# Loading of the LSTM weight chunks: each chunk split into two half-width DMAs with a semaphore each, new pacing on the sync queue, and the consumers' waits adjusted

A Trainium2 kernel in raw Bass, reviewed for correctness before it was run.

## The reference

~~~python
import numpy as np
import jax
import jax.numpy as jnp
def _softmax(x, axis=-1):
    return jax.nn.softmax(x, axis=axis)
def _gelu(x):
    return jax.nn.gelu(x, approximate=True)
def _silu(x):
    return jax.nn.silu(x)
def _sigmoid(x):
    return jax.nn.sigmoid(x)
def _layernorm(x, axis=-1, eps=1e-05):
    m = jnp.mean(x, axis=axis, keepdims=True)
    v = jnp.var(x, axis=axis, keepdims=True)
    return (x - m) / jnp.sqrt(v + eps)
def _scatter_add(tgt, idx, src, axis=0):
    return tgt.at[idx].add(src)
def _segment_sum(src, seg, n):
    return jax.ops.segment_sum(src, seg, n)
kernel_name = 'mk_cond_resid_d2_seqx_r2_a05498'
def setup_inputs(seed: int=0):
    np.random.seed(seed)
    _w = jnp.asarray
    def _rec_inputs():
        import jax
        import jax.numpy as jnp
        _rk = jax.random.key(seed)
        x = -0.000125 + 0.9999 * jax.random.normal(jax.random.fold_in(_rk, 1), (32, 128, 512), jnp.float32)
        _lenS = 128 - jax.random.randint(jax.random.fold_in(_rk, 7), (32,), 0, max(1, 128 // 4) + 1, jnp.int32)
        _lenS2 = 128 - jax.random.randint(jax.random.fold_in(_rk, 8), (32,), 0, max(1, 128 // 4) + 1, jnp.int32)
        cond_1024 = -0.00493535 + 1.00056 * jax.random.normal(jax.random.fold_in(_rk, 11), (32, 512), jnp.float32)
        return (x, cond_1024)
    x, cond_1024 = _rec_inputs()
    def _L0_cond_setup():
        import jax, jax.numpy as jnp
        import numpy as np
        N, T, D, H = (64, 256, 512, 512)
        key = jax.random.key(seed)
        k1, k2, k3, k4 = jax.random.split(key, 4)
        x = jax.random.normal(k1, (N, T, D), dtype=jnp.float32)
        h0 = jax.random.normal(k2, (N, H), dtype=jnp.float32)
        Wx = jax.random.normal(k3, (D, H), dtype=jnp.float32) / np.sqrt(D)
        Wh = jax.random.normal(k4, (H, H), dtype=jnp.float32) / np.sqrt(H)
        b = jnp.zeros((H,), dtype=jnp.float32)
        return {'x': x, 'h0': h0, 'Wx': Wx, 'Wh': Wh, 'b': b}
    _L0_cond_all = _L0_cond_setup()
    _L0_cond_in = {k: v for k, v in _L0_cond_all.items() if k in ('Wx', 'Wh', 'b')}
    del _L0_cond_all
    def _L1_cond_setup():
        import jax, jax.numpy as jnp
        import numpy as np
        import math
        N, T, D, H = (64, 256, 512, 512)
        key = jax.random.key(seed)
        k1, k2, k3, k4 = jax.random.split(key, 4)
        x = jax.random.normal(k1, (N, T, D), dtype=jnp.float32)
        h0 = jax.random.normal(k2, (N, H), dtype=jnp.float32)
        Wx = jax.random.normal(k3, (D, 4 * H), dtype=jnp.float32) / math.sqrt(D)
        Wh = jax.random.normal(k4, (H, 4 * H), dtype=jnp.float32) / math.sqrt(H)
        b = jnp.zeros((4 * H,), dtype=jnp.float32)
        return {'x': x, 'h0': h0, 'Wx': Wx, 'Wh': Wh, 'b': b}
    _L1_cond_all = _L1_cond_setup()
    _L1_cond_in = {k: v for k, v in _L1_cond_all.items() if k in ('Wx', 'Wh', 'b')}
    del _L1_cond_all
    return {'x': x, 'cond_1024': cond_1024, 'L0_cond_Wx': _L0_cond_in['Wx'], 'L0_cond_Wh': _L0_cond_in['Wh'], 'L0_cond_b': _L0_cond_in['b'], 'L1_cond_Wx': _L1_cond_in['Wx'], 'L1_cond_Wh': _L1_cond_in['Wh'], 'L1_cond_b': _L1_cond_in['b']}
def reference(x, cond_1024, L0_cond_Wx, L0_cond_Wh, L0_cond_b, L1_cond_Wx, L1_cond_Wh, L1_cond_b):
    import jax
    import jax.numpy as jnp
    def _L0_cond_ref(x, h0, Wx, Wh, b):
        import jax, jax.numpy as jnp
        import numpy as np
        N, T, D, H = (64, 256, 512, 512)
        xW = jnp.einsum('ntd,dh->nth', x, Wx) + b
        xW_t = jnp.swapaxes(xW, 0, 1)
        def step(prev_h, xw):
            next_h = jnp.tanh(prev_h @ Wh + xw)
            return (next_h, next_h)
        _, h_t = jax.lax.scan(step, h0, xW_t)
        return jnp.swapaxes(h_t, 0, 1)
    def _L1_cond_ref(x, h0, Wx, Wh, b):
        import jax, jax.numpy as jnp
        import numpy as np
        import math
        N, T, D, H = (64, 256, 512, 512)
        Hdim = h0.shape[1]
        xW = jnp.einsum('ntd,dg->ntg', x, Wx) + b
        def step(carry, xw_t):
            prev_h, prev_c = carry
            a = xw_t + prev_h @ Wh
            i = jax.nn.sigmoid(a[:, :Hdim])
            f = jax.nn.sigmoid(a[:, Hdim:2 * Hdim])
            o = jax.nn.sigmoid(a[:, 2 * Hdim:3 * Hdim])
            g = jnp.tanh(a[:, 3 * Hdim:])
            next_c = f * prev_c + i * g
            next_h = o * jnp.tanh(next_c)
            return ((next_h, next_c), next_h)
        c0 = jnp.zeros_like(h0)
        _, hs = jax.lax.scan(step, (h0, c0), jnp.swapaxes(xW, 0, 1))
        return jnp.swapaxes(hs, 0, 1)
    x = x + _L0_cond_ref(x, cond_1024, L0_cond_Wx, L0_cond_Wh, L0_cond_b)
    x = x + _L1_cond_ref(x, cond_1024, L1_cond_Wx, L1_cond_Wh, L1_cond_b)
    return x
_drawn_inputs = setup_inputs
def setup_inputs(seed=0):
    import zlib
    import numpy as np
    out = dict(_drawn_inputs(seed))
    spreads = {'L0_cond_b': (0.0, 0.1), 'L1_cond_b': (0.0, 0.295)}
    factors = {}
    for name, (base, spread) in spreads.items():
        noise = np.random.default_rng([zlib.crc32(name.encode()), seed]).standard_normal(out[name].shape)
        drawn = base * np.exp(spread * noise) if base else spread * noise
        out[name] = jnp.asarray(drawn.astype(out[name].dtype))
    for name, factor in factors.items():
        out[name] = (out[name] * factor).astype(out[name].dtype)
    return out
~~~

## The kernel before

This version passed the check below.

Parts that the change does not touch are left out, as marked.

~~~python
from contextlib import ExitStack
import concourse.bass as bass
from concourse import mybir
ALU = mybir.AluOpType
ACT = mybir.ActivationFunctionType
F32 = mybir.dt.float32
F16 = mybir.dt.float16
BF16 = mybir.dt.bfloat16
I32 = mybir.dt.int32
P = 128
TG = 4
DMA = 16
LAG = 7
NX = 8
N0 = 2
S1 = 8
G1 = S1 // TG
S2 = 28
G2 = S2 // TG
S3 = 120
R0 = 16
RG = R0 // TG
RS = R0 + 2
def rnn_lstm_kernel(nc, x, h0, WxR, WhR, bR, WxL, WhL, bL, out):
    B, T, D = x.shape
    H = WhR.shape[0]
    J = H // P
    G = WhL.shape[1] // H
    GH = G * H
    GU = G * P
    NG = T // TG
    assert D == H and B * J == P and TG * B == P and J == TG and GU == 512 and B == 32
    ctx = ExitStack()
    with ctx:
        def sb(name, shape, dt=F32):
            return ctx.enter_context(nc.sbuf_tensor(name, shape, dt))
        def bank(name):
            return ctx.enter_context(nc.psum_tensor(name, [P, 512], F32))
        def sem(name):
            return ctx.enter_context(nc.semaphore(name))
        whl_raw = [sb(f"whl_raw{k}", [P, GH]) for k in range(J)]
        wxl_raw = [sb(f"wxl_raw{k}", [P, GH]) for k in range(J)]
        whl = [[sb(f"whl_hi{k}", [P, GH], F16) for k in range(J)], [sb(f"whl_lo{k}", [P, GH], F16) for k in range(J)]]
        wxl = [[sb(f"wxl_hi{k}", [P, GH], F16) for k in range(J)], [sb(f"wxl_lo{k}", [P, GH], F16) for k in range(J)]]
        wr_raw = [sb("whr_raw", [P, J * H]), sb("wxr_raw", [P, J * H])]
        wr = [[sb(f"whr_{part}", [P, J * H], F16) for part in ("hi", "lo")], [sb(f"wxr_{part}", [P, J * H], F16) for part in ("hi", "lo")]]
# ... lines 47 to 79 left out
        w_power = sb("w_power", [P, 2])
        w_inverse = sb("w_inverse", [P, 2])
        w_scale = sb("w_scale", [P, 2])
        g_bound = sb("g_bound", [P, NG])
        g_power = sb("g_power", [P, NG])
        table_first = sb("table_first", [P, 1])
        m_unscale = sb("m_unscale", [P, 1])
        m_scale = sb("m_scale", [P, 1])
        factors = sb("factors", [P, 6])
        g_products = sb("g_products", [P, 6, NG])
        g_inverses = sb("g_inverses", [P, 6, NG])
        r_peak = sb("r_peak", [P, 2])
        r_power = sb("r_power", [P, 2])
        r_inverse = sb("r_inverse", [P, 2])
        r_scale = sb("r_scale", [P, 2])
        unscale, unscale_r = g_products[:, 0, :], g_products[:, 3, :]
        g_scale, g_scale_r = g_inverses[:, 1:3, :], g_inverses[:, 4:6, :]
        OF_H, OF_X = 0, 1
        X_PEAK = 8
        R_PEAK = 8 + NG
        bias_rows_l, bias_rows_r, spread_j = pre_l[0:J, :], pre_r[0:J, :], gates[0:J, 0:P]
        yT.append(whl_raw[0][:, 0:TG * P].rearrange("p (k t b) -> p k t b", k=J, t=TG))
        y16 = [[whl_raw[3][:, (2 * part + i) * 2 * P:(2 * part + i + 1) * 2 * P].bitcast(F16).rearrange("p (k m) -> p k m", k=J)
                for i in range(2)] for part in (0, 1)]
        def t_halves(home):
            return [home[:, part * H * 2:(part + 1) * H * 2].bitcast(F16).rearrange("p (k n) -> p k n", k=2) for part in (0, 1)]
        tw = {n: t_halves(home) for n, home in zip((1, 2, 3, 4), (whl_raw[0], whl_raw[1], whl_raw[2], wr_raw[OF_X]))}
        yA = [wr_raw[OF_H][:, i * 8 * P:(i + 1) * 8 * P].rearrange("p (a k q b) -> p a k q b", a=8, k=2, q=2) for i in range(2)]
        yS = [[wxl_raw[0][:, (2 * part + i) * 448:(2 * part + i + 1) * 448].bitcast(F16) for i in range(2)] for part in (0, 1)]
        peak_row, peak_largest, peak_wide = wxl_raw[2][0:1, 0:4 * P], wxl_raw[2][0:1, 4 * P:4 * P + 4], wxl_raw[3][:, 0:4]
        HALF = 2 * P
        zeros, bias_diff, u2 = [wxl_raw[1][:, i * HALF:(i + 1) * HALF] for i in range(3)]
        in_21 = [wxl_raw[1][:, (3 + i) * HALF:(4 + i) * HALF] for i in range(2)]
        in_22 = [wxl_raw[1][:, (5 + i) * HALF:(6 + i) * HALF] for i in range(2)]
        ps_l = [bank(f"ps_l{i}") for i in range(4)]
        ps_pk = bank("ps_pk")
        ps_r = [bank("ps_r0"), bank("ps_r1")]
        s_h0 = sem("h0_loaded")
        s_wr = [sem("whr_loaded"), sem("wxr_loaded")]
        s_bias_r = sem("bias_r_loaded")
        s_bias_l = sem("bias_l_loaded")
        s_whl = [sem(f"whl_loaded{k}") for k in range(J)]
        s_wxl = [sem(f"wxl_loaded{k}") for k in range(J)]
        x_in = [sem(f"x_loaded{i}") for i in range(NX)]
        c_zero = sem("c_zeroed")
        spread_j_done = sem("spread_j_done")
        bias_mm = sem("bias_product")
        bias_done = sem("bias_spread")
        h0_turned = sem("h0_turned")
        w_peaked = [sem("whl_peaked"), sem("wxl_peaked")]
        ident_zero = sem("ident_zeroed")
        ident_done = sem("ident_done")
        ones_done = sem("ones_done")
        peaks_T = sem("peaks_turned")
        peaks_col = sem("peaks_of_columns")
        peaks_diag = sem("peaks_on_diagonal")
        peaks_all = sem("peaks_of_all_partitions")
        row_loaded = sem("peaks_in_a_row")
        row_reduced = sem("peaks_of_the_row")
        wide_loaded = sem("peaks_sent_to_all_partitions")
        w_step = [sem("whl_scale_step"), sem("wxl_scale_step")]
        w_high = [sem("whl_high"), sem("wxl_high")]
        w_split = [sem("whl_split"), sem("wxl_split")]
        x_turned = sem("x_turned")
        x_peaked = sem("x_peaked")
        scale_step = sem("scale_step")
        rnn_mm = sem("rnn_product")
        rnn_pre = sem("rnn_preactivation")
        rnn_h = sem("rnn_h")
        rnn_hT = sem("rnn_h_turned")
        r_peaked = sem("rnn_weights_peaked")
        r_step = sem("rnn_weight_scale_step")
        r_high = [sem("whr_high"), sem("wxr_high")]
        m_step = sem("mixed_scale_step")
        r_split = sem("rnn_weights_split")
        x16_high = sem("x16_high")
        x16_split = sem("x16_split")
        x_mm = sem("rnn_input_product")
        r16_out = sem("rnn_other_half_out")
        r16_sum = sem("rnn_other_half_with_bias")
        bias_r_zeros = sem("bias_r_zeros")
        r_seeded = sem("rnn_bias_in_place")
        rnn_hi = sem("rnn_hT_high")
        rnn_lo = sem("rnn_hT_low")
# ... lines 164 to 200 left out
        END = T + LAG
        EXCHANGE_R = 0
        EXCHANGE = {OF_H: 1, OF_X: 2}
        R_SCALE_AT = 3
        SCALE_AT = {OF_H: 5, OF_X: 9}
        BATCHES = [(G1, 2)] + [(g, 4) for g in range(4, NG, 4)]
        BY_PRODUCT = 3
        BATCH_AT = [10, 12] + [TG * g - 6 for g, _ in BATCHES[2:BY_PRODUCT]] + [TG * g - 7 for g, _ in BATCHES[BY_PRODUCT:]]
        PRODUCT_AT, TRANSFER_AT = BATCH_AT[:BY_PRODUCT], BATCH_AT[BY_PRODUCT:]
        EXCHANGE_BEHIND = {BATCHES[i][0] - 4: i for i in range(BY_PRODUCT, len(BATCHES))}
        TURN_X_AT = {2: 1, 4: 2}
        TURN_X_AT.update({4 * g - 4: g for g in range(3, NG)})
        PEAK_AT = {8: [2, 3], 9: [4], 10: [5], 11: [6, 7]}
        PEAK_AT.update({4 * g - 19: [g] for g in range(8, NG)})
        W_MAX_AT = {5: (OF_X, 0)}
        W_LOW_AT = {6: [(OF_H, 0)], 7: [(OF_H, 1), (OF_H, 2)], 8: [(OF_H, 3)], 10: [(OF_X, 0)], 11: [(OF_X, 1)], 12: [(OF_X, 2)], 13: [(OF_X, 3)]}
        R_LOW_AT = {14: OF_X, 15: OF_H}
        W_BOUND_AT = {0: [(OF_H, 0)], 1: [(OF_H, 1)], 3: [(OF_H, 2)], 4: [(OF_H, 3)], 6: [(OF_X, 1)], 7: [(OF_X, 2)], 8: [(OF_X, 3)]}
        W_HIGH_AT = {5: [(OF_H, 0)], 6: [(OF_H, 1)], 7: [(OF_H, 2), (OF_H, 3)], 10: [(OF_X, 0), (OF_X, 1)], 11: [(OF_X, 2)], 12: [(OF_X, 3)]}
        R_HIGH_AT = {11: OF_X, 13: OF_H}
        FIRST_PRODUCTS = 2
        LAST_PRODUCTS = 9
        STEP_0_AT = {2: [0], 3: [1], 4: [2], 5: [3]}
        Y_SCALE_AT = {6: 0, 8: 1}
        T_ORDER = (1, 3, 2, 4)
        T_MADE_AT = {15 + i: range(3 * i, min(3 * i + 3, 32)) for i in range(11)}
        T_HIGH_AT = {18: [(1, 0)], 20: [(1, 1)], 21: [(3, 0)], 22: [(3, 1)], 24: [(2, 0)], 25: [(2, 1)], 27: [(4, 0)], 28: [(4, 1)]}
        T_LOW_AT = {19: [(1, 0)], 21: [(1, 1)], 22: [(3, 0)], 23: [(3, 1)], 25: [(2, 0)], 26: [(2, 1)], 28: [(4, 0)], 29: [(4, 1)]}
        CONST_AT = 30
        W_STEPS = 5
        X_STEPS = 4
        R_STEPS = 6
        def exchange_x(i):
            return i + 3
        def group_scales(eng, g):
            eng.wait_ge(scale_step, X_STEPS * (batch_of(g) + 1))
        def y_turned(g):
            return yT[g if g < 3 else (g - 3) % 2]
# ... lines 239 to 241 left out
        IN_PAIRS = S2 + LAG - 1
        def pair_step(p):
            return S2 + 2 * p
        def gates_psum(s, half):
            if s < S3:
                return ps_l[s % 4][:, half * HALF:(half + 1) * HALF]
            return ps_l[(s - S2) // 2 % 2 * 2 + half][:, s % 2 * HALF:(s % 2 + 1) * HALF]
        def y_splits(s):
            return s // TG - G1 + 1 if s < S2 else G2 - G1 + (s - S2) // 2 + 1
        def batch_of(g):
            return 0 if g < 4 else g // 4
        def r_parts(halves, whole):
            rows = J // 2 * H
            dst, src = [v[:, rows:2 * rows].rearrange("p (k m n) -> p k m n", k=J // 2, m=2) for v in (halves, whole)]
            return [(halves[:, 0:rows], whole[:, 0:rows])] + [(dst[:, :, 1 - m, :], src[:, :, m, :]) for m in (0, 1)]
        def y_pair(v, t):
            return v.rearrange("p (a q b) -> p a q b", q=2, b=B)[:, :, t // 2, :]
        def y_pair_f32(g, t):
            return yA[g % 2][:, 1:8, :, t // 2, :].rearrange("p a k b -> p (a k) b")
        def t_block(n, chunk):
            rows = wxl_raw[chunk if n in (1, 3) else 2 + chunk]
            return rows[:, 0:GH // 2] if n in (1, 4) else rows[:, GH // 2:GH]
        raw = [whl_raw, wxl_raw]
        split = [whl, wxl]
        def wait(eng, s, value):
            if value > 0:
                eng.wait_ge(s, value)
        def group(step):
            return step // TG, step % TG
        def sliced_dram(t, first):
            v = t.rearrange("b t (j u) -> j b t u", j=J)
            return [v[j, :, first:first + TG, :] for j in range(J)]
        def chunk_rows(w, k):
            return w.rearrange("(p k) n -> k p n", k=J)[k]
        def by_chunk(v):
            return v.rearrange("p (l k) -> p k l", k=J)
        def quarter(j):
            return slice(j * B, (j + 1) * B)
        def input_product_done(eng, s):
            if s == 0:
                eng.wait_ge(lstm_mm, 1)
            elif s > 0:
                eng.wait_ge(xl_mm, s)
        def x_loaded(eng, g):
            eng.wait_ge(x_in[g % NX], DMA * J * (g // NX + 1))
        def store_last(eng, j):
            done = stored if j < 2 else stored_by_act
            eng.dma_start(sliced_dram(out, T - TG)[j][:, TG - 1, :], xb[(NG - 1) % NX][quarter(j), TG - 1, :]).then_inc(done, DMA)
        block = ctx.enter_context(nc.Block())
        def load_x(eng, g):
            for j, src in enumerate(sliced_dram(x, g * TG)):
                eng.dma_start(xb[g % NX][quarter(j), :, :], src).then_inc(x_in[g % NX], DMA)
        @block.sync
        def _(sp):
            def load_chunk(dst, w, k, loaded, behind):
                sp.wait_ge(behind, DMA)
                sp.dma_start(dst, chunk_rows(w, k)).then_inc(loaded, DMA)
            sp.dma_start(wr_raw[OF_X][:, :], WxR.rearrange("(p k) n -> p (k n)", k=J)).then_inc(s_wr[OF_X], DMA)
            sp.dma_start(wr_raw[OF_H][:, :], WhR.rearrange("(p k) n -> p (k n)", k=J)).then_inc(s_wr[OF_H], DMA)
            load_chunk(whl_raw[0][:, :], WhL, 0, s_whl[0], s_wr[OF_X])
            load_chunk(whl_raw[1][:, :], WhL, 1, s_whl[1], s_wr[OF_X])
            load_x(sp, 1)
            load_chunk(whl_raw[2][:, :], WhL, 2, s_whl[2], s_wr[OF_H])
            load_chunk(whl_raw[3][:, :], WhL, 3, s_whl[3], s_whl[0])
            load_x(sp, 2)
            load_chunk(wxl_raw[0][:, :], WxL, 0, s_wxl[0], s_whl[1])
            load_chunk(wxl_raw[1][:, :], WxL, 1, s_wxl[1], s_whl[2])
            load_chunk(wxl_raw[2][:, :], WxL, 2, s_wxl[2], s_whl[3])
            load_chunk(wxl_raw[3][:, :], WxL, 3, s_wxl[3], s_wxl[0])
            sp.wait_ge(s_wxl[2], DMA)
            load_x(sp, 3)
            for g in range(4, NX):
                load_x(sp, g)
            def peaks_to_row(i):
                first, count = BATCHES[i]
                sp.wait_ge(x_peaked, first + count - G1)
                if i == BY_PRODUCT:
                    sp.wait_ge(t_split, 8)
                wait(sp, row_reduced, i - BY_PRODUCT)
                sp.dma_start(peak_row,
                             peaks[:, X_PEAK + first:X_PEAK + first + count]).then_inc(row_loaded, DMA)
            def peaks_to_all(i):
                n = i - BY_PRODUCT
                sp.wait_ge(row_reduced, n + 1)
                wait(sp, scale_step, X_STEPS * (i - 1) + 1 if n > 0 else 0)
                sp.dma_start(peak_wide, peak_largest.unsqueeze(1).broadcast_to([1, P, 4])).then_inc(wide_loaded, DMA)
            for g in range(NG - 1):
                if g in EXCHANGE_BEHIND:
                    peaks_to_row(EXCHANGE_BEHIND[g])
                    peaks_to_all(EXCHANGE_BEHIND[g])
                sp.wait_ge(out_done, TG * (g + 1))
                for j, dst in enumerate(sliced_dram(out, g * TG)):
                    sp.dma_start(dst, xb[g % NX][quarter(j), :, :]).then_inc(stored, DMA)
                if g + NX < NG:
                    sp.wait_ge(stored, DMA * J * (g + 1))
                    load_x(sp, g + NX)
            sp.wait_ge(out_done, T - 1)
            for j, dst in enumerate(sliced_dram(out, T - TG)):
                sp.dma_start(dst[:, 0:TG - 1, :], xb[(NG - 1) % NX][quarter(j), 0:TG - 1, :]).then_inc(stored, DMA)
            sp.wait_ge(out_done, T)
            for j in (0, 1):
                store_last(sp, j)
            sp.wait_ge(stored, DMA * (J * (NG + 1) - 2))
            sp.wait_ge(stored_by_act, 2 * DMA)
        @block.gpsimd
        def _(pool):
            nc.gpsimd.memset(ident[:, :], 0.0).then_inc(ident_zero, 1)
            pool.wait_ge(ident_zero, 1)
            nc.gpsimd.affine_select(out=ident[:, :], in_=ident[:, :], compare_op=ALU.not_equal, fill=1.0, base=0,
                                    pattern=[[-1, P]], channel_multiplier=1).then_inc(ident_done, 1)
            nc.gpsimd.memset(ones[:, :], 1.0).then_inc(ones_done, 1)
            nc.gpsimd.memset(bias_r_0[:, P:2 * P], 0.0).then_inc(bias_r_zeros, 1)
            def add_out(s):
# ... lines 355 to 370 left out
            def t_piece(i):
# ... lines 372 to 375 left out
                if i % 8 == 0:
                    wait(pool, t_made, i)
                top, bottom = wxl_raw[chunk], wxl_raw[2 + chunk]
                left, right = slice(cols, cols + HALF), slice(GH // 2 + cols, GH // 2 + cols + HALF)
                dst, a, b = {1: (top[:, left], top[:, right], top[:, left]),
                             3: (top[:, right], bottom[:, right], top[:, right]),
                             2: (bottom[:, right], bottom[:, right], top[:, left]),
                             4: (bottom[:, left], bottom[:, left], bottom[:, right])}[n]
                nc.gpsimd.tensor_tensor(dst, a, b, ALU.subtract).then_inc(t_made, 1)
            def constants():
                pool.wait_ge(t_split, 4)
# ... lines 387 to 449 left out
        def _(act):
# ... lines 451 to 492 left out
                                     scale=g_scale[:, OF_X, g:g + 1]).then_inc(y_high, 1)
            def t_block_high(n, chunk):
                act.wait_ge(t_made, 8 * T_ORDER.index(n) + 4 * (chunk + 1))
                act.wait_ge(y_split, 1)
                if n == 4:
                    act.wait_ge(r_split, 6)
                    act.wait_ge(x_mm, R0)
                nc.scalar.activation(tw[n][0][:, chunk, :], t_block(n, chunk), ACT.Copy,
                                     scale=w_scale[:, OF_X:OF_X + 1]).then_inc(t_high, 1)
            def zero_first(p):
                s = pair_step(p)
                act.wait_ge(const_done, 2)
                act.wait_ge(lstm_pre, 2 * (s - 2))
                nc.scalar.activation(gates_psum(s, 0), zeros, ACT.Copy).then_inc(a_zeroed, 1)
            def bias_second(p):
                s = pair_step(p)
                act.wait_ge(lstm_pre, 2 * (s - 2))
                g, _ = group(s)
                nc.scalar.activation(gates_psum(s + 1, 1), bias_l[:, HALF:GU], ACT.Copy,
                                     scale=g_inverses[:, 0, g:g + 1]).then_inc(b_biased, 1)
            def copy_m1(p):
                s = pair_step(p)
                act.wait_ge(m1_mm, p + 1)
                nc.scalar.activation(gates_psum(s, 1), gates_psum(s, 0), ACT.Copy).then_inc(m1_copied, 1)
            def copy_m7(p):
                s = pair_step(p)
                act.wait_ge(m5_mm, p + 1)
                nc.scalar.activation(gates_psum(s + 1, 0), gates_psum(s + 1, 1), ACT.Copy).then_inc(m7_copied, 1)
            def take_u2(p):
                s = pair_step(p)
                g, _ = group(s)
                act.wait_ge(m6_mm, p + 1)
                wait(act, in_21_done, p)
                nc.scalar.activation(u2, gates_psum(s, 1), ACT.Copy, scale=unscale[:, g:g + 1]).then_inc(u2_out, 1)
            def take_u4(p):
                s = pair_step(p)
                g, _ = group(s)
                act.wait_ge(m5_mm, p + 1)
                act.wait_ge(lstm_pre, 2 * (s - 2))
                nc.scalar.activation(in_22[p % 2], gates_psum(s, 1), ACT.Copy, scale=unscale[:, g:g + 1]).then_inc(u4_out, 1)
            def weight_bound(of, k):
                act.wait_ge((s_whl, s_wxl)[of][k], DMA)
                nc.scalar.activation(split[of][1][k][:, :].bitcast(BF16), raw[of][k][:, :], ACT.Abs,
                                     accum_out=peaks[:, J * of + k:J * of + k + 1]).then_inc(w_peaked[of], 1)
            def rnn_weight_bound():
                act.wait_ge(s_wr[OF_H], DMA)
                nc.scalar.activation(wr[OF_H][1][:, :].bitcast(BF16), wr_raw[OF_H][:, :], ACT.Abs,
                                     accum_out=peaks[:, R_PEAK + OF_H:R_PEAK + OF_H + 1]).then_inc(r_peaked, 1)
            def weight_high(of, k):
                act.wait_ge(w_step[of], W_STEPS)
                nc.scalar.activation(split[of][0][k][:, :], raw[of][k][:, :], ACT.Copy,
                                     scale=w_scale[:, of:of + 1]).then_inc(w_high[of], 1)
            def rnn_weight_high(of):
                act.wait_ge(r_step, R_STEPS)
                for dst, src in r_parts(wr[of][0], wr_raw[of]):
                    nc.scalar.activation(dst, src, ACT.Copy, scale=r_scale[:, of:of + 1]).then_inc(r_high[of], 1)
            def other_half_out(r):
                g, t = group(r)
                act.wait_ge(rnn_mm, r + 1)
                act.wait_ge(rnn_pre, r - 1)
                nc.scalar.activation(xr[r % 2][0:64, :], ps_r[r % 2][64:128, P:2 * P], ACT.Copy, scale=unscale_r[64:128, g:g + 1])
                nc.scalar.activation(xr[r % 2][64:128, :], ps_r[r % 2][0:64, P:2 * P], ACT.Copy,
                                     scale=unscale_r[0:64, g:g + 1]).then_inc(r16_out, 1)
            def seed_r(r):
                g, t = group(r)
                act.wait_ge(rnn_pre, r - 1)
                group_scales(act, g)
                if r == RS:
                    act.wait_ge(bias_r_zeros, 1)
                nc.scalar.activation(ps_r[r % 2][:, 0:2 * P], bias_r_0[:, :], ACT.Copy,
                                     scale=g_inverses[:, 3, g:g + 1]).then_inc(r_seeded, 1)
            def rnn_h_hi(r):
                g = (r + 1) // TG
                act.wait_ge(rnn_hT, r + 2)
                act.wait_ge(rnn_mm, r + 1)
                group_scales(act, g)
                nc.scalar.activation(hT_r_hi[:, :, :], hT_r[:, :, :], ACT.Copy, scale=g_scale_r[:, OF_H, g:g + 1]).then_inc(rnn_hi, 1)
            def gate_values(s):
                act.wait_ge(lstm_pre, 2 * s + 1)
                nc.scalar.activation(gates[:, 0:2 * P], pre_l[:, 0:2 * P], ACT.Sigmoid).then_inc(lstm_act, 1)
                act.wait_ge(lstm_pre, 2 * s + 2)
                nc.scalar.activation(gates[:, 3 * P:GU], pre_l[:, 3 * P:GU], ACT.Tanh).then_inc(lstm_act, 1)
                nc.scalar.activation(gates[:, 2 * P:3 * P], pre_l[:, 2 * P:3 * P], ACT.Sigmoid).then_inc(lstm_act, 1)
# ... lines 576 to 634 left out
        def _(dve):
# ... lines 636 to 708 left out
                nc.vector.tensor_scalar(r_peak[:, :], ps_pk[:, P:P + 2], 2.0 ** -60, None, ALU.max).then_inc(r_step, 1)
                dve.wait_ge(r_step, 1)
                nc.vector.tensor_scalar(r_power[:, :].bitcast(I32), r_peak[:, :].bitcast(I32), 0x7F800000, None,
                                        ALU.bitwise_and).then_inc(r_step, 1)
                dve.wait_ge(r_step, 2)
                nc.vector.tensor_scalar(r_inverse[:, :], r_power[:, :], 2.0 ** -14, None, ALU.mult).then_inc(r_step, 1)
                dve.wait_ge(r_step, 3)
                nc.vector.reciprocal(r_scale[:, :], r_inverse[:, :]).then_inc(r_step, 1)
                unit_and_products(3, r_inverse, r_scale, 2.0 ** -14, r_step, 4)
            def x_power(i):
                (first, count), done = BATCHES[i], scale_step
                cols = slice(first, first + count)
                if i < BY_PRODUCT:
                    dve.wait_ge(peaks_all, exchange_x(i) + 1)
                    all_peaks = ps_pk[:, P:P + count]
                else:
                    dve.wait_ge(wide_loaded, DMA * (i - BY_PRODUCT + 1))
                    all_peaks = peak_wide
                nc.vector.tensor_scalar(g_bound[:, cols], all_peaks, 1.0, None, ALU.add).then_inc(done, 1)
                dve.wait_ge(done, X_STEPS * i + 1)
                nc.vector.tensor_scalar(g_power[:, cols].bitcast(I32), g_bound[:, cols].bitcast(I32), 0x7F800000, None,
                                        ALU.bitwise_and).then_inc(done, 1)
            def scales(i, done, step):
                first, count = BATCHES[i]
                cols, shape = slice(first, first + count), [P, 6, count]
                nc.vector.tensor_tensor(g_products[:, :, cols], g_power[:, cols].unsqueeze(1).broadcast_to(shape),
                                        factors[:, :].unsqueeze(2).broadcast_to(shape), ALU.mult).then_inc(done, 1)
                dve.wait_ge(done, step + 1)
                nc.vector.reciprocal(g_inverses[:, :, cols], g_products[:, :, cols]).then_inc(done, 1)
            def reduce_row(i):
                n = i - BY_PRODUCT
                dve.wait_ge(row_loaded, DMA * (n + 1))
                wait(dve, wide_loaded, DMA * n)
                nc.vector.tensor_reduce(peak_largest, peak_row.rearrange("o (p c) -> o c p", c=4), mybir.AxisListType.X,
                                        ALU.max).then_inc(row_reduced, 1)
            def x_scale(i):
                dve.wait_ge(w_step[OF_X], W_STEPS + 2)
                dve.wait_ge(scale_step, X_STEPS * i + 2)
                dve.wait_ge(r_step, R_STEPS)
                scales(i, scale_step, X_STEPS * i + 2)
            def weight_max(of, k):
                dve.wait_ge((s_whl, s_wxl)[of][k], DMA)
                nc.vector.tensor_reduce(peaks[:, J * of + k:J * of + k + 1], raw[of][k][:, :], mybir.AxisListType.X, ALU.max,
                                        apply_absolute_value=True).then_inc(w_peaked[of], 1)
            def rnn_weight_peak():
                dve.wait_ge(s_wr[OF_X], DMA)
                nc.vector.tensor_reduce(peaks[:, R_PEAK + OF_X:R_PEAK + OF_X + 1], wr_raw[OF_X][:, :], mybir.AxisListType.X, ALU.max,
                                        apply_absolute_value=True).then_inc(r_peaked, 1)
            def rnn_weight_low(of):
                dve.wait_ge(r_high[of], 3)
                for (dst, src), (high, _) in zip(r_parts(wr[of][1], wr_raw[of]), r_parts(wr[of][0], wr_raw[of])):
                    nc.vector.scalar_tensor_tensor(out=dst, in0=src, scalar=r_scale[:, of:of + 1],
                                                   in1=high, op0=ALU.mult, op1=ALU.subtract).then_inc(r_split, 1)
            def weight_low(of, k):
                dve.wait_ge(w_high[of], k + 1)
                nc.vector.scalar_tensor_tensor(out=split[of][1][k][:, :], in0=raw[of][k][:, :], scalar=w_scale[:, of:of + 1],
                                               in1=split[of][0][k][:, :], op0=ALU.mult, op1=ALU.subtract).then_inc(w_split[of], 1)
            def t_block_low(n, chunk):
                dve.wait_ge(t_high, 2 * T_ORDER.index(n) + chunk + 1)
                nc.vector.scalar_tensor_tensor(out=tw[n][1][:, chunk, :], in0=t_block(n, chunk), scalar=w_scale[:, OF_X:OF_X + 1],
                                               in1=tw[n][0][:, chunk, :], op0=ALU.mult, op1=ALU.subtract).then_inc(t_split, 1)
            def unscale_l(s):
                g, _ = group(s)
                return 1.0 if s < N0 else m_unscale[:, :] if s < S1 else unscale[:, g:g + 1]
            def cell(s):
                if s == 0:
                    dve.wait_ge(bias_done, 2)
                if s < S3:
                    dve.wait_ge(lstm_mm, s + 1)
                else:
                    dve.wait_ge(lstm_if_mm, s - S3 + 1)
                added = [bias_l[:, 0:HALF], bias_l[:, HALF:GU]]
                if s >= S2 and s % 2:
                    p = (s - S2) // 2
                    added = [in_21[p % 2], in_22[p % 2]]
                    dve.wait_ge(in_21_done, p + 1)
                    dve.wait_ge(u4_out, p + 1)
                for half in (0, 1):
                    if half == 1 and s >= S3:
                        dve.wait_ge(lstm_mm, s + 1)
                    nc.vector.scalar_tensor_tensor(out=pre_l[:, half * HALF:(half + 1) * HALF], in0=gates_psum(s, half),
                                                   scalar=unscale_l(s),
                                                   in1=added[half], op0=ALU.mult, op1=ALU.add).then_inc(lstm_pre, 1)
# ... lines 792 to 884 left out
                    reduce_row(BATCH_AT.index(k - 1))
                if k == SCALE_AT[OF_X]:
                    spread(EXCHANGE[OF_X], J)
                for of, chunk in W_LOW_AT.get(k, []):
                    weight_low(of, chunk)
                if LAG <= k < R0:
                    rnn_add(k)
                if R0 <= k < T:
                    rnn_add_r16(k)
                if k in R_LOW_AT:
                    rnn_weight_low(R_LOW_AT[k])
                if LAG <= k and k in TURN_X_AT:
                    turn_x(TURN_X_AT[k])
                for g in PEAK_AT.get(k, []):
                    peak_of_x(g)
                for n_t, chunk in T_LOW_AT.get(k, []):
                    t_block_low(n_t, chunk)
                if t == 0 and G1 <= n - 1 < G2:
                    y_lo(n - 1)
                if S2 <= k - 3 < T and k % 2:
                    y_pair_lo(k - 3)
                if t == 2 and RG <= n + 1 < NG:
                    x16_lo(n + 1)
                if LAG <= k < T:
                    rnn_turn(k)
                if k == SCALE_AT[OF_X]:
                    weight_scale(OF_X)
                if k - 1 in PRODUCT_AT:
                    x_power(BATCH_AT.index(k - 1))
                    x_scale(BATCH_AT.index(k - 1))
                if k - 2 in TRANSFER_AT:
                    x_power(BATCH_AT.index(k - 2))
                    x_scale(BATCH_AT.index(k - 2))
        @block.tensor
        def _(pe):
            def gate_slice(w, j):
                return w[:, :].rearrange("p (g j u) -> p j g u", j=J, u=P)[:, j, :, :]
            def step_0_recurrent(chunks):
                pe.wait_ge(h0_turned, 1)
                pe.wait_ge(bias_done, 1)
                for k in chunks:
                    pe.wait_ge(s_whl[k], DMA)
                    for j in range(J):
                        nc.tensor.matmul(ps_l[0][quarter(j), :], h0T[:, k * B:(k + 1) * B], gate_slice(whl_raw[k], j),
                                         start=(k == 0), stop=False)
            def step_0_input(k):
                pe.wait_ge(yT_done, 1)
                pe.wait_ge(s_wxl[k], DMA)
                for j in range(J):
                    last = nc.tensor.matmul(ps_l[0][quarter(j), :], yT[0][:, k, 0, :], gate_slice(wxl_raw[k], j),
                                            start=False, stop=(k == J - 1))
                if k == J - 1:
                    last.then_inc(lstm_mm, 1)
            def recurrent_l(s):
                if s < N0:
                    pe.wait_ge(lstm_hT, s)
                    for k in range(J):
                        for j in range(J):
                            last = nc.tensor.matmul(ps_l[s % 4][quarter(j), :], hT_l[:, k, :], gate_slice(whl_raw[k], j),
                                                    start=False, stop=(k == J - 1))
                    last.then_inc(lstm_mm, 1)
                    return
                m = s + 1 - N0
                if m == 1:
                    pe.wait_ge(w_split[OF_H], J)
                pe.wait_ge(lstm_hT_hi, m)
                for h_part, w_part in ((0, 0), (0, 1), (1, 0)):
                    if h_part == 1:
                        pe.wait_ge(lstm_hT_lo, m)
                    for k in range(J):
                        for j in range(J):
                            last = nc.tensor.matmul(ps_l[s % 4][quarter(j), :], (hT_hi, hT_lo)[h_part][:, k, :],
                                                    gate_slice(whl[w_part][k], j), start=False,
                                                    stop=(h_part == 1 and k == J - 1), skip_group_check=(s >= S2))
                last.then_inc(lstm_mm, 1)
            def recurrent_halves(s):
                m = s + 1 - N0
                def parts_of(half, *parts):
                    for h_part, w_part in parts:
                        for k in range(J):
                            for j in range(J):
                                last = nc.tensor.matmul(gates_psum(s, half)[quarter(j), :], (hT_hi, hT_lo)[h_part][:, k, :],
                                                        gate_slice(whl[w_part][k], j)[:, 2 * half:2 * half + 2, :], start=False,
                                                        stop=(h_part == 1 and k == J - 1), skip_group_check=True)
                    return last
                pe.wait_ge(lstm_hT_hi, m)
                parts_of(0, (0, 0), (0, 1))
                parts_of(1, (0, 0), (0, 1))
                pe.wait_ge(lstm_hT_lo, m)
                parts_of(0, (1, 0)).then_inc(lstm_if_mm, 1)
                parts_of(1, (1, 0)).then_inc(lstm_mm, 1)
            def product_l(s):
# ... lines 977 to 980 left out
                if s < S1:
# ... lines 982 to 985 left out
                    for k in range(J):
                        for j in range(J):
                            last = nc.tensor.matmul(ps_l[s % 4][quarter(j), :], y_turned(g)[:, k, t, :], gate_slice(wxl_raw[k], j),
                                                    start=(k == 0), stop=False)
                    last.then_inc(xl_mm, 1)
# ... lines 991 to 995 left out
                for y_part, w_part in ((0, 0), (0, 1), (1, 0)):
                    for k in range(J):
                        for j in range(J):
                            last = nc.tensor.matmul(ps_l[s % 4][quarter(j), :], y16[y_part][g % 2][:, k, t * B:(t + 1) * B],
                                                    gate_slice(wxl[w_part][k], j), start=(y_part == w_part == 0 and k == 0),
                                                    stop=False)
                last.then_inc(xl_mm, 1)
            def block_product(p, n, parts, done=None):
# ... lines 1004 to 1007 left out
                for y_part, w_part, k in parts:
                    stationary = yS[y_part][g % 2].rearrange("p (a k q b) -> p a k q b", a=7, k=2, q=2)[:, block, k, t // 2, :]
                    if n == 1:
                        weights = wxl[w_part][k][:, 0:GH // 2]
                    elif n == 2:
                        weights = wxl[w_part][2 + k][:, 0:GH // 2]
                    elif n == 3:
                        weights = wxl[w_part][2 + k][:, GH // 2:GH]
                    else:
                        weights = tw[{4: 4, 5: 1, 6: 2, 7: 3}[n]][w_part][:, k, :]
# ... lines 1018 to 1023 left out
            ALL = [(0, 0, 0), (0, 0, 1), (0, 1, 0), (0, 1, 1), (1, 0, 0), (1, 0, 1)]
# ... lines 1025 to 1050 left out
            def product_r(r):
                g, t = group(r)
                if r == 0:
                    pe.wait_ge(s_wr[OF_X], DMA)
                if t == 0:
                    pe.wait_ge(x_turned, g + 1)
# ... lines 1057 to 1062 left out
            def recurrent_r(r):
                if r == 0:
                    pe.wait_ge(s_wr[OF_H], DMA)
                pe.wait_ge(rnn_hT, r + 1)
                for k in range(J):
# ... lines 1068 to 1198 left out
_INS = ["x", "cond_1024", "L0_cond_Wx", "L0_cond_Wh", "L0_cond_b", "L1_cond_Wx", "L1_cond_Wh", "L1_cond_b"]
def kernel(**inputs):
# ... lines 1201 to 1205 left out
    for name in _INS:
        a = np.ascontiguousarray(inputs[name])
        arrays[f"in_{name}"] = a
        args.append(nc.dram_tensor(f"in_{name}", a.shape, mybir.dt.from_np(a.dtype), kind="ExternalInput").ap())
    shape = inputs["x"].shape
    out = nc.dram_tensor("out_0", shape, F32, kind="ExternalOutput").ap()
# ... lines 1212 to 1215 left out
~~~

## The change

Each raw LSTM weight chunk of 128 × 2048 fp32 is now fetched as two transfers of 1024 columns. Each half is issued behind earlier halves, so that the sync queue keeps a small, even amount of weight traffic in flight. A helper, `chunk_loaded`, makes every reader of a raw chunk wait for both halves. The later x groups are also held until the last weight half has landed, so that they do not compete with the weights.

~~~diff
--- before.py
+++ after.py
@@ -117,10 +117,10 @@
         s_h0 = sem("h0_loaded")
         s_wr = [sem("whr_loaded"), sem("wxr_loaded")]
         s_bias_r = sem("bias_r_loaded")
         s_bias_l = sem("bias_l_loaded")
-        s_whl = [sem(f"whl_loaded{k}") for k in range(J)]
-        s_wxl = [sem(f"wxl_loaded{k}") for k in range(J)]
+        s_half = [[sem(f"{w}_half_loaded{k}") for k in range(J)] for w in ("whl", "wxl")]
+        s_rest = [[sem(f"{w}_rest_loaded{k}") for k in range(J)] for w in ("whl", "wxl")]
         x_in = [sem(f"x_loaded{i}") for i in range(NX)]
         c_zero = sem("c_zeroed")
         spread_j_done = sem("spread_j_done")
         bias_mm = sem("bias_product")
@@ -281,8 +281,11 @@
             if s == 0:
                 eng.wait_ge(lstm_mm, 1)
             elif s > 0:
                 eng.wait_ge(xl_mm, s)
+        def chunk_loaded(eng, of, k):
+            eng.wait_ge(s_half[of][k], DMA)
+            eng.wait_ge(s_rest[of][k], DMA)
         def x_loaded(eng, g):
             eng.wait_ge(x_in[g % NX], DMA * J * (g // NX + 1))
         def store_last(eng, j):
             done = stored if j < 2 else stored_by_act
@@ -292,25 +295,29 @@
             for j, src in enumerate(sliced_dram(x, g * TG)):
                 eng.dma_start(xb[g % NX][quarter(j), :, :], src).then_inc(x_in[g % NX], DMA)
         @block.sync
         def _(sp):
-            def load_chunk(dst, w, k, loaded, behind):
-                sp.wait_ge(behind, DMA)
-                sp.dma_start(dst, chunk_rows(w, k)).then_inc(loaded, DMA)
+            def load_chunk(of, k, two_ahead, ahead):
+                rows = chunk_rows((WhL, WxL)[of], k)
+                sp.wait_ge(two_ahead, DMA)
+                sp.dma_start(raw[of][k][:, 0:GH // 2], rows[:, 0:GH // 2]).then_inc(s_half[of][k], DMA)
+                sp.wait_ge(ahead, DMA)
+                sp.dma_start(raw[of][k][:, GH // 2:GH], rows[:, GH // 2:GH]).then_inc(s_rest[of][k], DMA)
             sp.dma_start(wr_raw[OF_X][:, :], WxR.rearrange("(p k) n -> p (k n)", k=J)).then_inc(s_wr[OF_X], DMA)
             sp.dma_start(wr_raw[OF_H][:, :], WhR.rearrange("(p k) n -> p (k n)", k=J)).then_inc(s_wr[OF_H], DMA)
-            load_chunk(whl_raw[0][:, :], WhL, 0, s_whl[0], s_wr[OF_X])
-            load_chunk(whl_raw[1][:, :], WhL, 1, s_whl[1], s_wr[OF_X])
+            load_chunk(OF_H, 0, s_wr[OF_X], s_wr[OF_X])
+            load_chunk(OF_H, 1, s_wr[OF_H], s_half[OF_H][0])
             load_x(sp, 1)
-            load_chunk(whl_raw[2][:, :], WhL, 2, s_whl[2], s_wr[OF_H])
-            load_chunk(whl_raw[3][:, :], WhL, 3, s_whl[3], s_whl[0])
+            load_chunk(OF_H, 2, s_rest[OF_H][0], s_half[OF_H][1])
+            load_chunk(OF_H, 3, s_rest[OF_H][1], s_half[OF_H][2])
             load_x(sp, 2)
-            load_chunk(wxl_raw[0][:, :], WxL, 0, s_wxl[0], s_whl[1])
-            load_chunk(wxl_raw[1][:, :], WxL, 1, s_wxl[1], s_whl[2])
-            load_chunk(wxl_raw[2][:, :], WxL, 2, s_wxl[2], s_whl[3])
-            load_chunk(wxl_raw[3][:, :], WxL, 3, s_wxl[3], s_wxl[0])
-            sp.wait_ge(s_wxl[2], DMA)
+            load_chunk(OF_X, 0, s_rest[OF_H][2], s_half[OF_H][3])
+            load_chunk(OF_X, 1, s_rest[OF_H][3], s_half[OF_X][0])
+            load_chunk(OF_X, 2, s_rest[OF_X][0], s_half[OF_X][1])
+            load_chunk(OF_X, 3, s_rest[OF_X][1], s_half[OF_X][2])
+            sp.wait_ge(s_rest[OF_X][2], DMA)
             load_x(sp, 3)
+            sp.wait_ge(s_rest[OF_X][3], DMA)
             for g in range(4, NX):
                 load_x(sp, g)
             def peaks_to_row(i):
                 first, count = BATCHES[i]
@@ -530,9 +537,9 @@
                 act.wait_ge(m5_mm, p + 1)
                 act.wait_ge(lstm_pre, 2 * (s - 2))
                 nc.scalar.activation(in_22[p % 2], gates_psum(s, 1), ACT.Copy, scale=unscale[:, g:g + 1]).then_inc(u4_out, 1)
             def weight_bound(of, k):
-                act.wait_ge((s_whl, s_wxl)[of][k], DMA)
+                chunk_loaded(act, of, k)
                 nc.scalar.activation(split[of][1][k][:, :].bitcast(BF16), raw[of][k][:, :], ACT.Abs,
                                      accum_out=peaks[:, J * of + k:J * of + k + 1]).then_inc(w_peaked[of], 1)
             def rnn_weight_bound():
                 act.wait_ge(s_wr[OF_H], DMA)
@@ -746,9 +753,9 @@
                 dve.wait_ge(scale_step, X_STEPS * i + 2)
                 dve.wait_ge(r_step, R_STEPS)
                 scales(i, scale_step, X_STEPS * i + 2)
             def weight_max(of, k):
-                dve.wait_ge((s_whl, s_wxl)[of][k], DMA)
+                chunk_loaded(dve, of, k)
                 nc.vector.tensor_reduce(peaks[:, J * of + k:J * of + k + 1], raw[of][k][:, :], mybir.AxisListType.X, ALU.max,
                                         apply_absolute_value=True).then_inc(w_peaked[of], 1)
             def rnn_weight_peak():
                 dve.wait_ge(s_wr[OF_X], DMA)
@@ -922,15 +929,15 @@
             def step_0_recurrent(chunks):
                 pe.wait_ge(h0_turned, 1)
                 pe.wait_ge(bias_done, 1)
                 for k in chunks:
-                    pe.wait_ge(s_whl[k], DMA)
+                    chunk_loaded(pe, OF_H, k)
                     for j in range(J):
                         nc.tensor.matmul(ps_l[0][quarter(j), :], h0T[:, k * B:(k + 1) * B], gate_slice(whl_raw[k], j),
                                          start=(k == 0), stop=False)
             def step_0_input(k):
                 pe.wait_ge(yT_done, 1)
-                pe.wait_ge(s_wxl[k], DMA)
+                chunk_loaded(pe, OF_X, k)
                 for j in range(J):
                     last = nc.tensor.matmul(ps_l[0][quarter(j), :], yT[0][:, k, 0, :], gate_slice(wxl_raw[k], j),
                                             start=False, stop=(k == J - 1))
                 if k == J - 1:
~~~

## The check

The check is the build for the chip, then a run in the instruction-level simulator with its race detector on. The run must end, and the outputs must be finite and agree with the reference within bounds. The ways it can end:

A. it passes
B. a data race: two accesses to the same memory (SBUF, PSUM or DRAM) that nothing orders, a PSUM bank conflict among them
C. a semaphore race: a wait that different increments can meet, or an increment or clear that is not ordered with a wait and can change what the wait sees
D. deadlock or hang: instructions wait on each other for ever, whether the build finds the cycle, the simulator stops, or the run times out
E. NaN or inf turns up in an output or on the way
F. wrong values: finite, but they differ from the reference by more than the check allows
G. a read of memory that was never written or still holds another tile's data, or an access out of bounds
H. the build refuses the kernel: no space, an operand or instruction that the hardware rules do not allow, or a check of the builder such as low-precision accumulation
I. the chip stops the program with an error

## The review, before the run

**Coverage of each raw chunk.** `GH` is 4 × 512 = 2048. The DMAs write `raw[of][k][:, 0:GH // 2]` and `raw[of][k][:, GH // 2:GH]`, which are columns 0–1023 and 1024–2047. The source is sliced the same way, with no gap and no overlap. `raw = [whl_raw, wxl_raw]`, `(WhL, WxL)[of]` and the `("whl", "wxl")` order of `s_half` and `s_rest` all agree with `OF_H, OF_X = 0, 1`. The values in SBUF are unchanged.

**Readers of raw chunks.** The four places shown that waited on `s_whl` or `s_wxl` were `weight_bound` (act), `weight_max` (dve), `step_0_recurrent` and `step_0_input` (pe). All four now call `chunk_loaded`, which waits on both semaphores.
- Gate slices on pe (`gate_slice(whl_raw[k], j)`) span all four gates, so they touch both halves. Both halves are awaited.
- Later raw reads carry no load wait of their own. The `s < N0` branch of `recurrent_l` and the `s < S1` branch of `product_l` follow pe's own step 0 waits in program order.
- `weight_high` follows `w_step`, which depends on the peaks of all chunks. This covers `(OF_X, 0)`, whose load dve awaits. `weight_low` follows `w_high`.

**Semaphore counts.** Each of the 16 semaphores gets one DMA of +16 and is only waited at `DMA` = 16. No two in-flight transfers share one, so no wait can be met by a mixture of increments. The net addition is eight. The visible list plus the names used elsewhere comes to roughly 110, against 256 in hardware.

**Deadlock on the sync queue.** Traced in order, every wait names a transfer already issued:
- H0 waits wr X twice.
- H1 waits wr H, then half H0.
- H2 waits rest H0, then half H1.
- H3 waits rest H1, then half H2.
- X0 waits rest H2, then half H3.
- X1 waits rest H3, then half X0.
- X2 waits rest X0, then half X1.
- X3 waits rest X1, then half X2.
- Next come rest X2, `load_x(sp, 3)`, rest X3, and groups 4–7.

None of these waits depends on a compute engine, so no cycle can form.

**Ordering that others might have inherited.** Before the change, wxl 2 was issued after whl 0–3 had landed, and wxl 3 after wxl 0. Now half X2 is issued after rest H0–H3, rest X0 and half H0–H3. Half X3 is issued after rest X1 as well. x group 1 was behind wr X only and is now behind wr X, wr H and half H0. x group 2 was behind whl 0 and is now behind both halves of whl 0 and more. Groups 3–7 still follow both halves of wxl 2: half X2 gates rest X3's issue, and rest X2 is waited directly. Nothing that an old load wait implied has been lost.

**Reuse of the raw buffers.** `peak_row` sits in `wxl_raw[2]` and `peak_wide` in `wxl_raw[3]`. Sync does not wait on half X3 directly. The first `peaks_to_row` waits `t_split` at 8, which follows `w_scale` and hence the peak of chunk X3, taken after `chunk_loaded`. `peaks_to_all` comes after it in the same queue. `yT[2]`, `y16`, `yS` and the `tw` homes in `whl_raw` keep their old orderings, which start from readers that now await both halves.

**DMA form.** Each half is 128 partitions with a contiguous 4 KiB run, one row per partition on both sides. By the Trainium skill's page "DMA: Bandwidth & Descriptors", 128 partitions use 16 engines and only the full 16 means that all data has landed. The code waits for exactly that.

**PSUM and numerics.** No matmul, flag, bank or scale changes. Engine programs apart from sync differ only by one extra wait per load.

**Least trusted place.** The omitted act, pool and pe lines deserve the least trust. A leftover `s_whl` or `s_wxl` there would be a Python name error. A raw read there that leaned on `s_half` alone could be a race. The visible consumers are converted consistently, and the omitted parts are stated to be untouched.

Chances: A 95%, B 1.5%, C 0.5%, D 1%, E 0.3%, F 0.4%, G 0.3%, H 0.8%, I 0.2%.

Forecast: A

## The result

The version passed the check. It also gave the right result on a Trainium2 chip.

## An earlier try

An earlier version of this change failed with a semaphore race:

~~~text
SemaphoreRace: SP (I-61) waits for semaphore $105 whl_loaded0 >= 16, which can be met by SP (I-55) (incremented it to 16) and also by SP (I-57) (incremented it to 32): on hardware the wait may pass after either.
~~~

From that version to this one:

~~~diff
--- before.py
+++ after.py
@@ -4,19 +4,18 @@
 ALU = mybir.AluOpType
 ACT = mybir.ActivationFunctionType
 F32 = mybir.dt.float32
 F16 = mybir.dt.float16
 BF16 = mybir.dt.bfloat16
 I32 = mybir.dt.int32
 P = 128
 TG = 4
 DMA = 16
-CHUNK = 2 * DMA
 LAG = 7
 NX = 8
 N0 = 2
 S1 = 8
 G1 = S1 // TG
 S2 = 28
 G2 = S2 // TG
 S3 = 120
 R0 = 16
@@ -113,20 +112,20 @@
         in_21 = [wxl_raw[1][:, (3 + i) * HALF:(4 + i) * HALF] for i in range(2)]
         in_22 = [wxl_raw[1][:, (5 + i) * HALF:(6 + i) * HALF] for i in range(2)]
         ps_l = [bank(f"ps_l{i}") for i in range(4)]
         ps_pk = bank("ps_pk")
         ps_r = [bank("ps_r0"), bank("ps_r1")]
         s_h0 = sem("h0_loaded")
         s_wr = [sem("whr_loaded"), sem("wxr_loaded")]
         s_bias_r = sem("bias_r_loaded")
         s_bias_l = sem("bias_l_loaded")
-        s_whl = [sem(f"whl_loaded{k}") for k in range(J)]
-        s_wxl = [sem(f"wxl_loaded{k}") for k in range(J)]
+        s_half = [[sem(f"{w}_half_loaded{k}") for k in range(J)] for w in ("whl", "wxl")]
+        s_rest = [[sem(f"{w}_rest_loaded{k}") for k in range(J)] for w in ("whl", "wxl")]
         x_in = [sem(f"x_loaded{i}") for i in range(NX)]
         c_zero = sem("c_zeroed")
         spread_j_done = sem("spread_j_done")
         bias_mm = sem("bias_product")
         bias_done = sem("bias_spread")
         h0_turned = sem("h0_turned")
         w_peaked = [sem("whl_peaked"), sem("wxl_peaked")]
         ident_zero = sem("ident_zeroed")
         ident_done = sem("ident_done")
@@ -277,50 +276,53 @@
         def by_chunk(v):
             return v.rearrange("p (l k) -> p k l", k=J)
         def quarter(j):
             return slice(j * B, (j + 1) * B)
         def input_product_done(eng, s):
             if s == 0:
                 eng.wait_ge(lstm_mm, 1)
             elif s > 0:
                 eng.wait_ge(xl_mm, s)
+        def chunk_loaded(eng, of, k):
+            eng.wait_ge(s_half[of][k], DMA)
+            eng.wait_ge(s_rest[of][k], DMA)
         def x_loaded(eng, g):
             eng.wait_ge(x_in[g % NX], DMA * J * (g // NX + 1))
         def store_last(eng, j):
             done = stored if j < 2 else stored_by_act
             eng.dma_start(sliced_dram(out, T - TG)[j][:, TG - 1, :], xb[(NG - 1) % NX][quarter(j), TG - 1, :]).then_inc(done, DMA)
         block = ctx.enter_context(nc.Block())
         def load_x(eng, g):
             for j, src in enumerate(sliced_dram(x, g * TG)):
                 eng.dma_start(xb[g % NX][quarter(j), :, :], src).then_inc(x_in[g % NX], DMA)
         @block.sync
         def _(sp):
             def load_chunk(of, k, two_ahead, ahead):
-                rows, loaded = chunk_rows((WhL, WxL)[of], k), (s_whl, s_wxl)[of][k]
-                sp.wait_ge(*two_ahead)
-                sp.dma_start(raw[of][k][:, 0:GH // 2], rows[:, 0:GH // 2]).then_inc(loaded, DMA)
+                rows = chunk_rows((WhL, WxL)[of], k)
+                sp.wait_ge(two_ahead, DMA)
+                sp.dma_start(raw[of][k][:, 0:GH // 2], rows[:, 0:GH // 2]).then_inc(s_half[of][k], DMA)
                 sp.wait_ge(ahead, DMA)
-                sp.dma_start(raw[of][k][:, GH // 2:GH], rows[:, GH // 2:GH]).then_inc(loaded, DMA)
+                sp.dma_start(raw[of][k][:, GH // 2:GH], rows[:, GH // 2:GH]).then_inc(s_rest[of][k], DMA)
             sp.dma_start(wr_raw[OF_X][:, :], WxR.rearrange("(p k) n -> p (k n)", k=J)).then_inc(s_wr[OF_X], DMA)
             sp.dma_start(wr_raw[OF_H][:, :], WhR.rearrange("(p k) n -> p (k n)", k=J)).then_inc(s_wr[OF_H], DMA)
-            load_chunk(OF_H, 0, (s_wr[OF_X], DMA), s_wr[OF_X])
-            load_chunk(OF_H, 1, (s_wr[OF_H], DMA), s_whl[0])
+            load_chunk(OF_H, 0, s_wr[OF_X], s_wr[OF_X])
+            load_chunk(OF_H, 1, s_wr[OF_H], s_half[OF_H][0])
             load_x(sp, 1)
-            load_chunk(OF_H, 2, (s_whl[0], CHUNK), s_whl[1])
-            load_chunk(OF_H, 3, (s_whl[1], CHUNK), s_whl[2])
+            load_chunk(OF_H, 2, s_rest[OF_H][0], s_half[OF_H][1])
+            load_chunk(OF_H, 3, s_rest[OF_H][1], s_half[OF_H][2])
             load_x(sp, 2)
-            load_chunk(OF_X, 0, (s_whl[2], CHUNK), s_whl[3])
-            load_chunk(OF_X, 1, (s_whl[3], CHUNK), s_wxl[0])
-            load_chunk(OF_X, 2, (s_wxl[0], CHUNK), s_wxl[1])
-            load_chunk(OF_X, 3, (s_wxl[1], CHUNK), s_wxl[2])
-            sp.wait_ge(s_wxl[2], CHUNK)
+            load_chunk(OF_X, 0, s_rest[OF_H][2], s_half[OF_H][3])
+            load_chunk(OF_X, 1, s_rest[OF_H][3], s_half[OF_X][0])
+            load_chunk(OF_X, 2, s_rest[OF_X][0], s_half[OF_X][1])
+            load_chunk(OF_X, 3, s_rest[OF_X][1], s_half[OF_X][2])
+            sp.wait_ge(s_rest[OF_X][2], DMA)
             load_x(sp, 3)
-            sp.wait_ge(s_wxl[3], CHUNK)
+            sp.wait_ge(s_rest[OF_X][3], DMA)
             for g in range(4, NX):
                 load_x(sp, g)
             def peaks_to_row(i):
                 first, count = BATCHES[i]
                 sp.wait_ge(x_peaked, first + count - G1)
                 if i == BY_PRODUCT:
                     sp.wait_ge(t_split, 8)
                 wait(sp, row_reduced, i - BY_PRODUCT)
                 sp.dma_start(peak_row,
@@ -530,19 +532,19 @@
                 wait(act, in_21_done, p)
                 nc.scalar.activation(u2, gates_psum(s, 1), ACT.Copy, scale=unscale[:, g:g + 1]).then_inc(u2_out, 1)
             def take_u4(p):
                 s = pair_step(p)
                 g, _ = group(s)
                 act.wait_ge(m5_mm, p + 1)
                 act.wait_ge(lstm_pre, 2 * (s - 2))
                 nc.scalar.activation(in_22[p % 2], gates_psum(s, 1), ACT.Copy, scale=unscale[:, g:g + 1]).then_inc(u4_out, 1)
             def weight_bound(of, k):
-                act.wait_ge((s_whl, s_wxl)[of][k], CHUNK)
+                chunk_loaded(act, of, k)
                 nc.scalar.activation(split[of][1][k][:, :].bitcast(BF16), raw[of][k][:, :], ACT.Abs,
                                      accum_out=peaks[:, J * of + k:J * of + k + 1]).then_inc(w_peaked[of], 1)
             def rnn_weight_bound():
                 act.wait_ge(s_wr[OF_H], DMA)
                 nc.scalar.activation(wr[OF_H][1][:, :].bitcast(BF16), wr_raw[OF_H][:, :], ACT.Abs,
                                      accum_out=peaks[:, R_PEAK + OF_H:R_PEAK + OF_H + 1]).then_inc(r_peaked, 1)
             def weight_high(of, k):
                 act.wait_ge(w_step[of], W_STEPS)
                 nc.scalar.activation(split[of][0][k][:, :], raw[of][k][:, :], ACT.Copy,
@@ -746,19 +748,19 @@
                 wait(dve, wide_loaded, DMA * n)
                 nc.vector.tensor_reduce(peak_largest, peak_row.rearrange("o (p c) -> o c p", c=4), mybir.AxisListType.X,
                                         ALU.max).then_inc(row_reduced, 1)
             def x_scale(i):
                 dve.wait_ge(w_step[OF_X], W_STEPS + 2)
                 dve.wait_ge(scale_step, X_STEPS * i + 2)
                 dve.wait_ge(r_step, R_STEPS)
                 scales(i, scale_step, X_STEPS * i + 2)
             def weight_max(of, k):
-                dve.wait_ge((s_whl, s_wxl)[of][k], CHUNK)
+                chunk_loaded(dve, of, k)
                 nc.vector.tensor_reduce(peaks[:, J * of + k:J * of + k + 1], raw[of][k][:, :], mybir.AxisListType.X, ALU.max,
                                         apply_absolute_value=True).then_inc(w_peaked[of], 1)
             def rnn_weight_peak():
                 dve.wait_ge(s_wr[OF_X], DMA)
                 nc.vector.tensor_reduce(peaks[:, R_PEAK + OF_X:R_PEAK + OF_X + 1], wr_raw[OF_X][:, :], mybir.AxisListType.X, ALU.max,
                                         apply_absolute_value=True).then_inc(r_peaked, 1)
             def rnn_weight_low(of):
                 dve.wait_ge(r_high[of], 3)
                 for (dst, src), (high, _) in zip(r_parts(wr[of][1], wr_raw[of]), r_parts(wr[of][0], wr_raw[of])):
@@ -922,25 +924,25 @@
                     x_scale(BATCH_AT.index(k - 2))
         @block.tensor
         def _(pe):
             def gate_slice(w, j):
                 return w[:, :].rearrange("p (g j u) -> p j g u", j=J, u=P)[:, j, :, :]
             def step_0_recurrent(chunks):
                 pe.wait_ge(h0_turned, 1)
                 pe.wait_ge(bias_done, 1)
                 for k in chunks:
-                    pe.wait_ge(s_whl[k], CHUNK)
+                    chunk_loaded(pe, OF_H, k)
                     for j in range(J):
                         nc.tensor.matmul(ps_l[0][quarter(j), :], h0T[:, k * B:(k + 1) * B], gate_slice(whl_raw[k], j),
                                          start=(k == 0), stop=False)
             def step_0_input(k):
                 pe.wait_ge(yT_done, 1)
-                pe.wait_ge(s_wxl[k], CHUNK)
+                chunk_loaded(pe, OF_X, k)
                 for j in range(J):
                     last = nc.tensor.matmul(ps_l[0][quarter(j), :], yT[0][:, k, 0, :], gate_slice(wxl_raw[k], j),
                                             start=False, stop=(k == J - 1))
                 if k == J - 1:
                     last.then_inc(lstm_mm, 1)
             def recurrent_l(s):
                 if s < N0:
                     pe.wait_ge(lstm_hT, s)
                     for k in range(J):
~~~

## Why

**What decides it.** In the version that passed, each half has its own semaphore, with one transfer that adds 16 in all and waits only at `DMA`, which is 16. In the earlier try both halves of a chunk incremented one semaphore. Readers waited for `CHUNK`, which was 32, but the sync queue also waited for 16 on it. The race detector refused that.

The semaphore and value in the message identify the wait. Only one wait on the sync queue of that version asks for 16 on `whl_loaded0`. It is `sp.wait_ge(ahead, DMA)` in `load_chunk(OF_H, 1, (s_wr[OF_H], DMA), s_whl[0])`. Chunk 0's call waited only on `s_wr[OF_X]`, for both halves, so its two transfers could be in flight together before that wait. The Trainium skill's page "DMA: Bandwidth & Descriptors" says that a transfer's increments come from engines that finish independently. A count of 16 could therefore be part one half and part the other.

Six later calls had the same kind of wait, on `s_whl[1]` to `s_whl[3]` and `s_wxl[0]` to `s_wxl[2]`. The message names only the first one.

By reading, the ambiguous wait only paced the queue, since every reader shown waited for 32, a total that needs both halves. The check still refuses the wait itself. What that version would compute with the detector off was not run.

**Readers of the raw chunks.** `chunk_loaded` waits on `s_half[of][k]` and then on `s_rest[of][k]`. `weight_bound`, `weight_max`, `step_0_recurrent` and `step_0_input` all call it. Together the two waits cover the whole chunk. No wait on sync orders the first half of chunk 0 before its second half. With only the `s_half` wait, columns 1024–2047 of chunk 0 could be read while they are still being written (not run).

**The sync queue.** Each wait in the list of weight loads stands after the DMA that satisfies it. Call the halves H or X with a chunk number. H1 waits for half H0, H2 for rest H0 and half H1, and so on to X3, which waits for rest X1 and half X2. Up to `load_x(sp, g)` for group 7 no wait depends on a compute engine, so the list cannot form a cycle. Naming a half not yet issued, such as the chunk's own `s_rest`, would stop the queue for ever (not run).

**Reuse of the raw memory.** `peak_wide` lies in columns 0–3 of `wxl_raw[3]`, inside half X3. Sync waits for rest X3 and never for half X3. One wait that gives the order is `sp.wait_ge(t_split, 8)`. The matrices behind `t_split` are scaled with `w_scale`, which needs the peak of chunk X3. `weight_bound(OF_X, 3)` takes that peak after both halves.

**Shared semaphores that remain.** `x_in` still takes four transfers per group. `x_loaded` waits for `DMA * J * (g // NX + 1)`, the full total of 64 per group, so no partial count is trusted.

**What stays open.** The omitted lines are covered only by the clean run. Nothing shown says whether the new pacing is faster.

## On a chip

The version gave the right result on a Trainium2 chip, so the simulator's pass was borne out in that run. One run cannot sample every arrival order of the DMA increments; that no wait here depends on the order rests on the code, with one transfer per half semaphore, and on the page "DMA: Bandwidth & Descriptors", by which only the full 16 means that the data has landed.

## The review in hindsight

The forecast was right. The deciding step was the semaphore count: "Each of the 16 semaphores gets one DMA of +16 and is only waited at `DMA` = 16", followed by "no wait can be met by a mixture of increments". That is exactly the property the earlier try lacked. The trace of the sync queue and the remark that sync never waits on half X3, closed through `t_split`, also hold against the code.

One estimate was loose. The review set roughly 110 semaphores against the full 256. The earlier try's message numbers `whl_loaded0` as $105, although it is the sixth semaphore made in the visible list. If numbers are handed out in order, the list begins near 100 and the room is about 156. The kernel still fits, as the passing run shows, but on that reading the margin is smaller than the review implied.

## What to carry to other kernels

When one DMA is split into two, look at every wait on its semaphore, including waits that only pace the queue. While two transfers in flight share a semaphore, a wait for an intermediate value does not say which transfer landed; where one is shared, check that each wait asks for the full total of the transfers it counts, and that no transfer it leaves out can be in flight together with one of these. Give each transfer its own semaphore when any wait needs to tell them apart, and make each reader of the whole wait on all of them, because issue order on one queue does not by itself always order completion.
